# A change to a kernel

A Trainium2 kernel in raw Bass. Each change is traced through the code before it is run; then its result is given, and at the end why.

## The inputs

The reference program's inputs, by name, type and shape:

~~~text
x: float32 [32, 32, 256]
ctx_512: float32 [32, 257, 128]
L0_xattn_Wq: float32 [256, 256]
L0_xattn_bq: float32 [256]
L0_xattn_Wk: float32 [128, 256]
L0_xattn_bk: float32 [256]
L0_xattn_Wv: float32 [128, 256]
L0_xattn_bv: float32 [256]
L0_xattn_Wo: float32 [256, 256]
L0_xattn_bo: float32 [256]
L0_attn_gain: float32 []
L0_attn_w_q: float32 [256, 256]
L0_attn_w_k: float32 [256, 256]
L0_attn_w_v: float32 [256, 256]
L0_attn_w_o: float32 [256, 256]
L0_ffn_gate_w: float32 [8, 256]
L0_ffn_beta: float32 [8]
L0_ffn_gate_proj_w: float32 [8, 256, 512]
L0_ffn_up_proj_w: float32 [8, 256, 512]
L0_ffn_down_proj_w: float32 [8, 512, 256]
L0_ffn_shared_gate_w: float32 [1, 256, 512]
L0_ffn_shared_up_w: float32 [1, 256, 512]
L0_ffn_shared_down_w: float32 [1, 512, 256]
~~~

## The kernel

This version passes the check below. Parts that the changes do not touch are left out, as marked.

~~~python
import concourse.bass as bass
from concourse import mybir
from contextlib import ExitStack
F32 = mybir.dt.float32
F32R = mybir.dt.float32r
F16 = mybir.dt.float16
I32 = mybir.dt.int32
U32 = mybir.dt.uint32
ALU = mybir.AluOpType
ACT = mybir.ActivationFunctionType
AX = mybir.AxisListType
B, S, E = 32, 32, 256
LK, C = 257, 128
H, D = 16, 16
NE, M = 8, 512
P = 128
TOK = B * S
NT = TOK // P
SPT = P // S
G = 4
CB = 8
NCH = B // CB
CT = CB * S
LKP = LK + 1
TILES = (2 * TOK + NE * (P - 1)) // P
LN_EPS = 1e-5
MP_EPS = 1e-4
MP_MIX = 0.5 / (0.5 ** 2 + 0.5 ** 2) ** 0.5
ATT_SHIFT = -20.0
VW = S + 1
def perceiver_kernel(nc, a, out, xs_dram, ys_dram):
    ctx = ExitStack()
    with ctx:
        def sb(name, shape, dt=F32, stack=ctx):
            return stack.enter_context(nc.sbuf_tensor(name, shape, dt))
        def sem(name):
            return ctx.enter_context(nc.semaphore(name))
        bank = [ctx.enter_context(nc.psum_tensor(f"bank{i}", [P, 512], F32)) for i in range(8)]
        ident = sb("ident", [P, P])
        ident16 = sb("ident16", [P, P], F16)
        head_mask = sb("head_mask", [P, 8, 16])
        quad_mask = sb("quad_mask", [P, 4])
        tri = sb("tri", [P, P])
        ones = sb("ones", [P, P])
        iota_i = sb("iota_i", [P, 32], I32)
        iota_f = sb("iota_f", [P, 32])
        eps_ln = sb("eps_ln", [P, 1])
        shift_c = sb("shift_c", [P, 1])
        x = sb("x", [P, NT, E])
        xn = sb("xn", [P, NT, E])
        xnT = sb("xnT", [P, 2, TOK])
        acc = sb("acc", [P, NT, E])
        ln_st = sb("ln_st", [P, NT, 6])
        ln_mv = sb("ln_mv", [P, NT, 2])
        ln_rs = sb("ln_rs", [P, NT])
        wq = sb("wq", [P, 2, E])
# ... lines 57 to 116 left out
        bd = [sb(f"bd{i}", [P, 4, P], F32, sbk) for i in range(2)]
        rden = [sb(f"rden{i}", [P, 4], F32, sbk) for i in range(2)]
        oT = sb("oT", [P, 2, TOK], F32, sbk)
        sbk.close()
        sc = ExitStack()
        wdn = sb("wdn", [P, NE, 4, E], F32, sc)
        xrow = [sb(f"xrow{i}", [P, E], F32, sc) for i in range(2)]
        xT = [sb(f"xT{i}", [P, 2, P], F32, sc) for i in range(2)]
        sg = [sb(f"sg{i}", [P, M], F32, sc) for i in range(2)]
        hid = [sb(f"hid{i}", [P, M], F32, sc) for i in range(2)]
        hT = [sb(f"hT{i}", [P, 4, P], F32, sc) for i in range(2)]
        yrow = [sb(f"yrow{i}", [P, E], F32, sc) for i in range(2)]
        yg = [sb(f"yg{i}", [P, 2, E], F32, sc) for i in range(2)]
        lg = sb("lg", [P, NT, NE], F32, sc)
        sel = sb("sel", [P, NT, NE], F32, sc)
        top = sb("top", [P, NT, 8], F32, sc)
        tidx = sb("tidx", [P, NT, 8], U32, sc)
        tix = sb("tix", [P, 2, NT], F32, sc)
        oh = sb("oh", [P, 2, NT, NE], F32, sc)
        both = sb("both", [P, NT, NE], F32, sc)
        tmp = sb("tmp", [P, 2, NT, NE], F32, sc)
        gate = sb("gate", [P, 2, NT], F32, sc)
        before = sb("before", [P, NE, NT + 1], F32, sc)
# ... lines 140 to 144 left out
        tend = sb("tend", [P, NE + 1], F32, sc)
        cmpj = sb("cmpj", [P, 24, NE], F32, sc)
        te_f = sb("te_f", [P, 24], F32, sc)
        te_i = sb("te_i", [P, 24], I32, sc)
        sl_f = sb("sl_f", [P, 2, NT], F32, sc)
        sl_i = sb("sl_i", [P, 2, NT], I32, sc)
        sb("spacer", [P, 128], F32, sc)
        wgu = sb("wgu", [P, NE, 2, 2, M], F32, sc)
        sgu = sb("sgu", [P, 2, 2, M], F32, sc)
        sdn = sb("sdn", [P, 4, E], F32, sc)
        sc.close()
        def s_(names):
            return [sem(n) for n in names.split()]
        ld_x, ld_w, ld_m, ld_b, ld_s, ld_e, ld_d, zero_row, xs_zero = s_("ld_x ld_w ld_m ld_b ld_s ld_e ld_d zero_row xs_zero")
        ld_c = s_("ld_c0 ld_c1")
        pool_k, pool_c, dve_c, act_c = s_("pool_k pool_c dve_c act_c")
        ln_stat, ln_dev, ln_rows, ln_tr, ln_outA, ln_outV = s_("ln_stat ln_dev ln_rows ln_tr ln_outA ln_outV")
        res_bias = sem("res_bias")
        wkt_ps, wkt_ok, cl_ok, gwt_ok = s_("wkt_ps wkt_ok cl_ok gwt_ok")
        w4_sq, w4_rt, w4_n, w4_ps, w4_ok = s_("w4_sq w4_rt w4_n w4_ps w4_ok")
        Q_ps, q_out, q_his, q_los = s_("Q_ps q_out q_his q_los")
        QP_ps, qp_his, qp_los = s_("QP_ps qp_his qp_los")
        C_ps, c_his, c_los = s_("C_ps c_his c_los")
        V_ps, v_his, v_los = s_("V_ps v_his v_los")
        S_ps, mx, mxb, nmx, KB_ps, kb_out, exps, p_his, p_los, p_last = s_("S_ps mx mxb nmx KB_ps kb_out exps p_his p_los p_last")
        T_ps, t_out, U_ps, u_out = s_("T_ps t_out U_ps u_out")
        VL_ps, vl_out, heads_ok, CC_ps, cc_out, WO_ps, x2_ok = s_("VL_ps vl_out heads_ok CC_ps cc_out WO_ps x2_ok")
        QK_ps, qk_out, sq_ok, ss_ok, rt_ok, VT_ps, vt_out = s_("QK_ps qk_out sq_ok ss_ok rt_ok VT_ps vt_out")
        qkn_ok, qbA, qbP, SB_ps, exb, bd_ok, OB_ps, o_out, W2_ps, x3_ok = s_("qkn_ok qbA qbP SB_ps exb bd_ok OB_ps o_out W2_ps x3_ok")
        LG_ps, both_ok, RK_ps, gl_ok, ge_ok, te_ok, slot_ok, scat = s_("LG_ps both_ok RK_ps gl_ok ge_ok te_ok slot_ok scat")
        row_in, y_st, g_in = s_("row_in0 row_in1"), s_("y_st0 y_st1"), s_("g_in0 g_in1")
        XT_ps, xt_out, G_ps, GU_ps, silu_ok, hid_ok, HT_ps, ht_out, Y_ps, y_out = s_("XT_ps xt_out G_ps GU_ps silu_ok hid_ok HT_ps ht_out Y_ps y_out")
        o_ok, stored = s_("o_ok stored")
        N_SMALL, N_BIAS = 7, 4
        x_rows = a["x"].rearrange("b s e -> (b s) e").rearrange("(t p) e -> p t e", p=P)
        out_rows = out.rearrange("b s e -> (b s) e").rearrange("(t p) e -> p t e", p=P)
        c_rows = a["ctx_512"][:, 0:256, :].rearrange("b (t p) c -> p b t c", p=P)
        ps_s = bank[0:4]
        ps_t = bank[4:6]
        ps_x = bank[6]
        ps_u = bank[7]
        def wait(eng, s, v):
            if not isinstance(v, int) or v > 0:
                eng.wait_ge(s, v)
        def heads(v):
            return v.rearrange("p (h d) -> p h d", d=D)
        with nc.Block() as block:
            @block.sync
            def _(sp):
                sp.dma_start(x[:, 0:4, :], x_rows[:, 0:4, :]).then_inc(ld_x, 16)
                sp.dma_start(x[:, 4:8, :], x_rows[:, 4:8, :]).then_inc(ld_x, 16)
                sp.dma_start(wk[:, :], a["L0_xattn_Wk"]).then_inc(ld_w, 16)
                sp.dma_start(wq[:, :, :], a["L0_xattn_Wq"].rearrange("(k p) n -> p k n", p=P)).then_inc(ld_w, 16)
                sp.dma_start(wv[:, :], a["L0_xattn_Wv"]).then_inc(ld_w, 16)
                for dst, name in ((bq, "bq"), (bk, "bk")):
                    sp.dma_start(dst[:, :], a["L0_xattn_" + name].rearrange("(k p) -> p k", p=P), allow_slow_non_contiguous=True).then_inc(ld_w, 16)
                def context(c, h):
                    b0 = c * CB + 4 * h
                    for t in range(2):
                        sp.dma_start(cin[h][:, :, t, :], c_rows[:, bass.ds(b0, 4), t, :]).then_inc(ld_c[h], 16)
                    sp.dma_start(crow[h][:, :, :], a["ctx_512"][bass.ds(b0, 4), 256:257, :].rearrange("b a c -> a b c")).then_inc(ld_c[h], 16)
                context(0, 0)
                context(0, 1)
                sp.dma_start(last_all[:, :], a["ctx_512"][:, 256, :]).then_inc(ld_m, 16)
                sp.dma_start(gw[:, :], a["L0_ffn_gate_w"]).then_inc(ld_m, 16)
                for n, w in enumerate(("w_q", "w_k", "w_v", "w_o")):
                    sp.dma_start(wraw[:, n, :, :], a["L0_attn_" + w].rearrange("(o p) n -> p o n", p=P)).then_inc(ld_m, 16)
                sp.dma_start(wo[:, :, :], a["L0_xattn_Wo"].rearrange("(k p) n -> p k n", p=P)).then_inc(ld_m, 16)
                with sp.Fori(0, NCH - 1) as i:
                    for h in range(2):
                        sp.wait_ge(C_ps, i * CB + 4 * (h + 1))
                        context(i + 1, h)
                sp.wait_ge(WO_ps, NT)
                sp.dma_start(sgu[:, 0, :, :], a["L0_ffn_shared_gate_w"].rearrange("a (k p) m -> p (a k) m", p=P)).then_inc(ld_s, 16)
                sp.dma_start(sgu[:, 1, :, :], a["L0_ffn_shared_up_w"].rearrange("a (k p) m -> p (a k) m", p=P)).then_inc(ld_s, 16)
                sp.dma_start(sdn[:, :, :], a["L0_ffn_shared_down_w"].rearrange("a (k p) n -> p (a k) n", p=P)).then_inc(ld_s, 16)
                for e in range(NE):
                    sp.dma_start(wgu[:, e, 0, :, :], a["L0_ffn_gate_proj_w"][e].rearrange("(k p) m -> p k m", p=P)).then_inc(ld_e, 16)
                    sp.dma_start(wgu[:, e, 1, :, :], a["L0_ffn_up_proj_w"][e].rearrange("(k p) m -> p k m", p=P)).then_inc(ld_e, 16)
                sp.wait_ge(W2_ps, NT)
                for e in range(NE):
                    sp.dma_start(wdn[:, e, :, :], a["L0_ffn_down_proj_w"][e].rearrange("(k p) n -> p k n", p=P)).then_inc(ld_d, 16)
                def rows_in(n, s):
                    sp.dma_start(xrow[s][:, :], xs_dram[bass.ds(n * P, P), :]).then_inc(row_in[s], 16)
                def rows_out(n, s):
                    sp.wait_ge(y_out, n + 1 + NT)
                    sp.dma_start(ys_dram[bass.ds(n * P, P), :], yrow[s][:, :]).then_inc(y_st[s], 16)
                sp.wait_ge(scat, 16 * 2 * NT)
                rows_in(0, 0)
                rows_in(1, 1)
                for k in range(TILES):
                    if k + 2 < TILES:
                        sp.wait_ge(XT_ps, k + 1)
                        rows_in(k + 2, k % 2)
                    rows_out(k, k % 2)
                for t in range(NT):
                    sp.wait_ge(o_ok, t + 1)
                    sp.dma_start(out_rows[:, t, :], acc[:, t, :]).then_inc(stored, 16)
                sp.wait_ge(stored, 16 * NT)
            @block.gpsimd
            def _(pool):
                n = [0]
                def link(ins):
                    n[0] += 1
                    ins.then_inc(pool_c, 1)
                    pool.wait_ge(pool_c, n[0])
                for ap, v in ((ones, 1.0), (ident, 0.0), (tri, 1.0), (quad_mask, 1.0), (eps_ln, LN_EPS), (shift_c, ATT_SHIFT)):
                    link(pool.memset(ap[:, :], v))
                link(pool.memset(head_mask[:, :, :], 1.0))
# ... lines 254 to 261 left out
                link(pool.affine_select(out=quad_mask[:, :], in_=quad_mask[:, :], compare_op=ALU.is_ge, fill=0.0,
                                        base=S - 1, pattern=[[S, 4]], channel_multiplier=-1))
                link(pool.affine_select(out=tri[:, :], in_=tri[:, :], compare_op=ALU.is_ge, fill=0.0,
                                        base=-1, pattern=[[1, P]], channel_multiplier=-1))
                pool.iota(iota_i[:, :], pattern=[[1, 32]], base=0, channel_multiplier=0).then_inc(pool_k, 1)
                pool.dma_start(bv[:, :], a["L0_xattn_bv"].partition_broadcast(P)).then_inc(ld_b, 16)
                pool.dma_start(bo[:, :], a["L0_xattn_bo"].partition_broadcast(P)).then_inc(ld_b, 16)
                pool.dma_start(beta[:, :], a["L0_ffn_beta"].partition_broadcast(P)).then_inc(ld_b, 16)
                pool.dma_start(gain[:, :], a["L0_attn_gain"].partition_broadcast(P)).then_inc(ld_b, 16)
                pool.memset(acc[:, 0, :], 0.0).then_inc(zero_row, 1)
                pool.wait_ge(zero_row, 1)
                for j in range(TILES):
                    pool.dma_start(xs_dram[j * P:(j + 1) * P, :], acc[:, 0, :]).then_inc(xs_zero, 16)
                pool.wait_ge(ln_rows, NT)
                pool.wait_ge(ld_b, 16 * N_BIAS)
                for t in range(NT):
                    pool.tensor_tensor(out=x[:, t, :], in0=x[:, t, :], in1=bo[:, :], op=ALU.add).then_inc(res_bias, 1)
                def split(c, j):
                    g = c * CB + j
                    pool.wait_ge(exps, g * G + G)
                    wait(pool, T_ps, (g - 1) * 2)
                    pool.tensor_copy(stats[:, bass.ds(g, 1), 1, :],
                                     prob[j % 4][:, :, 256:257].rearrange("p g a -> p a g")).then_inc(p_last, 1)
                    pool.tensor_scalar(out=p_hi[j % 2][:, :, :], in0=prob[j % 4][:, :, 0:256], scalar1=1.0, scalar2=0.0,
                                       op0=ALU.mult, op1=ALU.add).then_inc(p_his, 1)
                    pool.wait_ge(p_his, g + 1)
                    pool.tensor_tensor(out=p_lo[j % 2][:, :, :], in0=prob[j % 4][:, :, 0:256], in1=p_hi[j % 2][:, :, :],
                                       op=ALU.subtract).then_inc(p_los, 1)
# ... lines 290 to 298 left out
                for t in range(NT):
                    pool.wait_ge(qkn_ok, t + 1)
                    wait(pool, SB_ps, 2 * (t - 1))
                    for b in (2, 3):
                        last = pool.tensor_scalar(out=qb[t % 2][:, :, b, :], in0=qn[t % 2][:, :].rearrange("p (h n) -> p h n", h=2),
                                                  scalar1=quad_mask[:, b:b + 1], scalar2=1.0, op0=ALU.mult, op1=ALU.mult)
                    last.then_inc(qbP, 1)
                pool.wait_ge(slot_ok, 1)
                pool.wait_ge(xs_zero, 16 * TILES)
                for t in range(NT):
                    for r in range(2):
                        pool.indirect_dma_start(xs_dram, bass.IndirectOffsetOnAxis(ap=sl_i[:, r, t:t + 1], axis=0),
                                                xn[:, t, :], None).then_inc(scat, 16)
                pool.wait_ge(y_st[0], 16 * (TILES // 2 + 1))
                pool.wait_ge(y_st[1], 16 * (TILES // 2))
                for t in range(NT):
                    wait(pool, o_ok, t - 1)
                    for r in range(2):
                        pool.indirect_dma_start(yg[t % 2][:, r, :], None, ys_dram,
                                                bass.IndirectOffsetOnAxis(ap=sl_i[:, r, t:t + 1], axis=0)).then_inc(g_in[t % 2], 16)
            @block.scalar
            def _(act):
                def copy(o, i):
                    return act.activation(o, i, ACT.Copy)
                def layer_norm(k, banks):
                    act.wait_ge(ln_stat, k + 1)
                    act.activation(ln_rs[:, :], ln_mv[:, :, 1], ACT.Sqrt, bias=eps_ln[:, 0:1]).then_inc(ln_dev, 1)
                    for h in range(2):
                        act.wait_ge(ln_tr, 4 * k + 2 * h + 1)
                        copy(xnT[:, 0, h * 512:(h + 1) * 512], banks[2 * h][:, :]).then_inc(ln_outA, 1)
                act.wait_ge(pool_k, 1)
                layer_norm(0, bank)
                act.wait_ge(w4_sq, 1)
# ... lines 332 to 338 left out
                def q_hi_(c):
                    act.wait_ge(q_out, 2 * c + 2)
                    copy(q_hi[:, :, :], q_f[:, :, :]).then_inc(q_his, 1)
                def c_hi_(c, j):
                    g = c * CB + j
                    act.wait_ge(C_ps, g + 1)
                    wait(act, S_ps, 2 * (g - 3))
                    copy(cT_hi[j % 4][:, 0:LK], ps_x[:, 0:LK]).then_inc(c_his, 1)
                def v_hi_(c, j):
                    g = c * CB + j
                    act.wait_ge(V_ps, g + 1)
                    copy(v_hi[j][:, :, :], ps_x[:, :].rearrange("p (t n) -> p t n", t=2)).then_inc(v_his, 1)
                def qp_view(t, p):
                    g, h0 = p // 2, 2 * (p % 2)
                    return t[:, :, g, h0:h0 + 2, :].rearrange("f b h q -> f h b q")
                def qp_hi_(c, p):
                    act.wait_ge(QP_ps, c * CB + p + 1)
                    if p == 0:
                        wait(act, S_ps, 2 * CB * c)
                    copy(qp_view(qp_hi, p), ps_s[p % 4][:, :].rearrange("f (h b q) -> f h b q", h=2, b=CB)).then_inc(qp_his, 1)
                def exp_(c, j, half):
                    n = c * CB + j
                    act.wait_ge(nmx, 2 * n + half + 1)
                    if half == 0:
                        wait(act, p_los, n - 3)
                        wait(act, p_last, n - 3)
                    for g in (2 * half, 2 * half + 1):
                        act.activation(prob[j % 4][:, g, :], ps_s[g][:, 0:LK], ACT.Exp, bias=negmax[j % 4][:, g:g + 1],
                                       accum_out=stats[:, bass.ds(n, 1), 0, g:g + 1]).then_inc(exps, 1)
                def step(c, j, ahead):
                    if j + 2 < CB:
                        exp_(c, j + 2, 0)
                    if j + 3 < CB:
                        c_hi_(c, j + 3)
                    if j + 2 < CB:
                        exp_(c, j + 2, 1)
                    if j + 3 < CB:
                        v_hi_(c, j + 3)
# ... lines 377 to 435 left out
                act.wait_ge(gl_ok, 1)
                act.activation(gate[:, :, :], gate[:, :, :], ACT.Exp, scale=-1.0).then_inc(ge_ok, 1)
                def silu(q):
                    s = q % 2
                    act.wait_ge(G_ps, q + 1)
                    wait(act, hid_ok, q - 1)
                    act.activation(sg[s][:, :], bank[2 * s][:, :], ACT.Silu).then_inc(silu_ok, 1)
                def hidden(q):
                    act.wait_ge(HT_ps, q + 1)
                    wait(act, Y_ps, q - 1)
                    copy(hT[q % 2][:, :, :], bank[5][:, :].rearrange("p (k n) -> p k n", k=4)).then_inc(ht_out, 1)
# ... lines 447 to 457 left out
            def _(dve):
                n = [0]
                def link(ins):
                    n[0] += 1
                    ins.then_inc(dve_c, 1)
                    dve.wait_ge(dve_c, n[0])
                def tt(o, i0, i1, op):
                    return dve.tensor_tensor(out=o, in0=i0, in1=i1, op=op)
                def layer_norm(k, banks, ready):
# ... lines 467 to 475 left out
                    for t in range(NT):
                        dve.tensor_scalar(out=xn[:, t, :], in0=x[:, t, :], scalar1=ln_mv[:, t, 0:1], scalar2=ln_rs[:, t:t + 1],
                                          op0=ALU.subtract, op1=ALU.mult).then_inc(ln_rows, 1)
                    for h in range(2):
                        dve.wait_ge(ln_tr, 4 * k + 2 * h + 2)
                        dve.tensor_copy(xnT[:, 1, h * 512:(h + 1) * 512], banks[2 * h + 1][:, :]).then_inc(ln_outV, 1)
                def x_in(t):
                    if t == 0:
                        dve.wait_ge(ld_x, 32)
                layer_norm(0, bank, x_in)
                dve.wait_ge(pool_k, 1)
                dve.tensor_copy(iota_f[:, :], iota_i[:, :]).then_inc(dve_c, 1)
                link(dve.tensor_copy(ident16[:, :], ident[:, :]))
# ... lines 489 to 493 left out
                link(last)
                dve.wait_ge(ld_w, 80)
                link(dve.tensor_copy(wv_hi[:, :], wv[:, :]))
                link(tt(wv_lo[:, :], wv[:, :], wv_hi[:, :].bitcast(F32), ALU.subtract))
# ... lines 498 to 508 left out
                def q_out_(c):
# ... lines 510 to 513 left out
                    for h in range(2):
                        dve.tensor_scalar(out=q_f[:, h, :], in0=ps_u[:, h * CT:(h + 1) * CT], scalar1=bq[:, h:h + 1],
                                          scalar2=float(D) ** -0.5, op0=ALU.add, op1=ALU.mult).then_inc(q_out, 1)
                    dve.wait_ge(q_his, c + 1)
                    tt(q_lo[:, :, :], q_f[:, :, :], q_hi[:, :, :].bitcast(F32), ALU.subtract).then_inc(q_los, 1)
                def c_lo_(c, j):
                    dve.wait_ge(c_his, c * CB + j + 1)
                    tt(cT_lo[j % 4][:, 0:LK], ps_x[:, 0:LK], cT_hi[j % 4][:, 0:LK].bitcast(F32), ALU.subtract).then_inc(c_los, 1)
                def v_lo_(c, j):
                    dve.wait_ge(v_his, c * CB + j + 1)
                    tt(v_lo[j][:, :, :], ps_x[:, :].rearrange("p (t n) -> p t n", t=2), v_hi[j][:, :, :], ALU.subtract).then_inc(v_los, 1)
                def qp_view(t, p):
                    g, h0 = p // 2, 2 * (p % 2)
                    return t[:, :, g, h0:h0 + 2, :].rearrange("f b h q -> f h b q")
                def qp_lo_(c, p):
                    dve.wait_ge(qp_his, c * CB + p + 1)
                    for h in range(2):
                        last = tt(qp_view(qp_lo, p)[:, h, :, :], ps_s[p % 4][:, h * CT:(h + 1) * CT].rearrange("f (b q) -> f b q", b=CB),
                                  qp_view(qp_hi, p)[:, h, :, :].bitcast(F32), ALU.subtract)
                    last.then_inc(qp_los, 1)
# ... lines 534 to 556 left out
                def t_out_(c, j, kt):
                    g = c * CB + j
                    dve.wait_ge(T_ps, 2 * g + kt + 1)
                    wait(dve, U_ps, g - 1)
                    dve.tensor_copy(pT[j % 2][:, kt, :, :].rearrange("p s n -> p (s n)").bitcast(U32),
                                    ps_t[kt][:, :].bitcast(U32)).then_inc(t_out, 1)
# ... lines 563 to 571 left out
                def step(c, j):
                    if j + 2 < CB:
                        max_(c, j + 2, 0)
                    t_out_(c, j, 0)
                    if j + 2 < CB:
                        max_(c, j + 2, 1)
                    t_out_(c, j, 1)
                    if j + 3 < CB:
                        c_lo_(c, j + 3)
                    u_out_(c, j)
                    if j + 3 < CB:
                        v_lo_(c, j + 3)
                def prelude(c, tail):
# ... lines 585 to 606 left out
                    if tail:
                        step(c - 1, CB - 1)
                    step(c, 0)
                    step(c, 1)
                dve.wait_ge(ld_m, 16 * N_SMALL)
                dve.wait_ge(ld_b, 16 * N_BIAS)
                dve.wait_ge(xs_zero, 16 * TILES)
                for w in range(4):
                    tt(wsq[:, 2 * w:2 * w + 2, :], wraw[:, w, :, :], wraw[:, w, :, :], ALU.mult).then_inc(dve_c, 1)
                n[0] += 4
                dve.wait_ge(dve_c, n[0])
                dve.tensor_reduce(wss[:, :, :], wsq.rearrange("p (w o) n -> p w o n", o=2), axis=AX.X, op=ALU.add).then_inc(w4_sq, 1)
                dve.wait_ge(w4_rt, 1)
                link(dve.tensor_scalar(out=wsc[:, :, :], in0=wsc[:, :, :], scalar1=E ** -0.5, scalar2=MP_EPS, op0=ALU.mult, op1=ALU.add))
                link(dve.reciprocal(wsc[:, :, :], wsc[:, :, :]))
                link(dve.tensor_scalar(out=wsc[:, :, :], in0=wsc[:, :, :], scalar1=gain[:, 0:1], scalar2=E ** -0.5, op0=ALU.mult, op1=ALU.mult))
                for w in range(4):
                    for o in range(2):
                        dve.tensor_scalar(out=wraw[:, w, o, :], in0=wraw[:, w, o, :], scalar1=wsc[:, w, o:o + 1], scalar2=None,
                                          op0=ALU.mult).then_inc(w4_n, 1)
                dve.wait_ge(wkt_ps, 2)
                dve.tensor_copy(gwT[:, :, :], bank[5][:, 0:16].rearrange("p (k e) -> p k e", k=2)).then_inc(gwt_ok, 1)
                link(dve.tensor_copy(clT[:, :], bank[5][:, 32:64]))
                dve.tensor_copy(clb[:, :, :], clT[:, :].rearrange("p (b a) -> p b a", a=1).to_broadcast([P, B, S])).then_inc(cl_ok, 1)
                prelude(0, False)
                with dve.Fori(0, NCH - 1) as i:
# ... lines 633 to 648 left out
                for t in range(NT):
                    dve.wait_ge(VL_ps, t + 1)
                    tt(heads(vl[t % 2][:, :]), heads(bank[t % 4][:, 0:E]),
                       sp_tok[:, 1, t, :].rearrange("p (h a) -> p h a", a=1).to_broadcast([P, H, D]), ALU.mult).then_inc(vl_out, 1)
                    dve.wait_ge(vl_out, t + 1)
                    link(tt(acc[:, t, :], acc[:, t, :], vl[t % 2][:, :], ALU.add))
                    link(tt(heads(acc[:, t, :]), heads(acc[:, t, :]),
                            rsum[:, t, :].rearrange("p (h a) -> p h a", a=1).to_broadcast([P, H, D]), ALU.mult))
                    tt(acc[:, t, :], acc[:, t, :], bv[:, :], ALU.add).then_inc(heads_ok, 1)
                dve.wait_ge(res_bias, NT)
                def x2_(t):
                    dve.wait_ge(WO_ps, t + 1)
                    tt(x[:, t, :], x[:, t, :], bank[t % 4][:, 0:E], ALU.add).then_inc(x2_ok, 1)
                    dve.wait_ge(x2_ok, t + 1)
                layer_norm(1, bank, x2_)
                link(dve.memset(vT[:, :, :, S:VW], 1.0))
                link(dve.memset(vT[:, :, B:B + 2, 0:S], 0.0))
                for t in range(NT):
                    dve.wait_ge(sq_ok, t + 1)
                    dve.tensor_reduce(ss[:, t, :], sq[t % 2][:, :].rearrange("p (h d) -> p h d", d=D), axis=AX.X, op=ALU.add).then_inc(ss_ok, 1)
                dve.wait_ge(rt_ok, 1)
                link(dve.tensor_scalar(out=rn[:, :, :], in0=rn[:, :, :], scalar1=D ** -0.5, scalar2=MP_EPS, op0=ALU.mult, op1=ALU.add))
# ... lines 671 to 680 left out
                def mask_(u):
                    dve.wait_ge(exb, u + 1)
                    wait(dve, OB_ps, u - 1)
                    tt(bd[u % 2][:, :, :], ex[u % 2][:, :, :],
                       head_mask[:, :, :].rearrange("p n (a k) -> p a (n k)", a=1).to_broadcast([P, 4, P]), ALU.mult).then_inc(bd_ok, 1)
                def o_(u):
                    t, h = u // 2, u % 2
                    dve.wait_ge(OB_ps, u + 1)
                    blk = bank[4 + u % 4][:, 0:4 * 3 * VW].rearrange("p (b n) -> p b n", b=4)
                    link(dve.reciprocal(rden[u % 2][:, :], blk[:, :, S]))
                    tt(oT[:, h, t * P:(t + 1) * P].rearrange("p (b s) -> p b s", b=4), blk[:, :, 0:S],
                       rden[u % 2][:, :].rearrange("p (b a) -> p b a", a=1).to_broadcast([P, 4, S]), ALU.mult).then_inc(o_out, 1)
                norm_(0)
                norm_(1)
# ... lines 695 to 705 left out
                def x3_(t):
                    dve.wait_ge(W2_ps, t + 1)
                    link(tt(xn[:, t, :], xn[:, t, :], bank[t % 4][:, 0:E], ALU.add))
                    dve.scalar_tensor_tensor(out=x[:, t, :], in0=xn[:, t, :], scalar=MP_MIX, in1=x[:, t, :], op0=ALU.mult,
                                             op1=ALU.add).then_inc(x3_ok, 1)
                    dve.wait_ge(x3_ok, t + 1)
                layer_norm(2, bank, x3_)
# ... lines 713 to 725 left out
                link(last)
                tt(both[:, :, :], oh[:, 0, :, :], oh[:, 1, :, :], ALU.add).then_inc(both_ok, 1)
                for r in range(2):
                    last = tt(tmp[:, r, :, :], oh[:, r, :, :], lg[:, :, :], ALU.mult)
                link(last)
                dve.tensor_reduce(gate[:, :, :], tmp[:, :, :, :], axis=AX.X, op=ALU.add).then_inc(gl_ok, 1)
                link(dve.memset(cz[:, :, 0:1], 0.0))
                link(dve.memset(cm[:, :, :], 1.0))
# ... lines 734 to 744 left out
                link(dve.tensor_scalar(out=sel[:, 1, :], in0=tend[:, 0:NE], scalar1=float(P), scalar2=None, op0=ALU.mult))
                link(tt(slot[:, :, :], before[:, :, 0:NT].rearrange("p e t -> p t e"), sel[:, 1:2, :].to_broadcast([P, NT, NE]), ALU.add))
                link(tt(slot[:, :, :], slot[:, :, :], bank[4][:, 128:192].rearrange("p (t e) -> p t e", t=NT), ALU.add))
                for r in range(2):
                    last = tt(tmp[:, r, :, :], oh[:, r, :, :], slot[:, :, :], ALU.mult)
                link(last)
                link(dve.tensor_reduce(sl_f[:, :, :], tmp[:, :, :, :], axis=AX.X, op=ALU.add))
                dve.tensor_copy(sl_i[:, :, :], sl_f[:, :, :]).then_inc(slot_ok, 1)
                link(tt(cmpj[:, :, :], iota_f[:, 0:24].rearrange("p (j a) -> p j a", a=1).to_broadcast([P, 24, NE]),
                        tend[:, 1:NE + 1].rearrange("p (a e) -> p a e", a=1).to_broadcast([P, 24, NE]), ALU.is_ge))
                link(dve.tensor_reduce(te_f[:, :], cmpj[:, :, :], axis=AX.X, op=ALU.add))
                dve.tensor_scalar(out=te_i[:, :], in0=te_f[:, :], scalar1=float(NE - 1), scalar2=None, op0=ALU.min).then_inc(te_ok, 1)
                dve.wait_ge(ge_ok, 1)
                link(dve.tensor_scalar(out=gate[:, :, :], in0=gate[:, :, :], scalar1=1.0, scalar2=None, op0=ALU.add))
                link(dve.reciprocal(gate[:, :, :], gate[:, :, :]))
                def up(q):
                    s = q % 2
                    dve.wait_ge(silu_ok, q + 1)
                    dve.wait_ge(GU_ps, q + 1)
                    wait(dve, HT_ps, q - 1)
                    tt(hid[s][:, :], sg[s][:, :], bank[2 * s + 1][:, :], ALU.mult).then_inc(hid_ok, 1)
                def xt_(k):
                    dve.wait_ge(XT_ps, k + 1)
                    dve.tensor_copy(xT[k % 2][:, :, :], bank[4][:, 0:256].rearrange("p (k n) -> p k n", k=2)).then_inc(xt_out, 1)
                def y_(q):
                    s = q % 2
                    dve.wait_ge(Y_ps, q + 1)
                    if q < NT:
                        tt(acc[:, q, :], x[:, q, :], bank[6 + s][:, 0:E], ALU.add).then_inc(y_out, 1)
                    else:
                        wait(dve, y_st[s], (q - NT) // 2 * 16)
                        dve.tensor_copy(yrow[s][:, :], bank[6 + s][:, 0:E]).then_inc(y_out, 1)
                up(0)
                for q in range(NT - 1):
                    up(q + 1)
                    y_(q)
                y_(NT - 1)
                xt_(0)
                xt_(1)
                up(NT)
                for k in range(TILES):
                    if k + 2 < TILES:
                        xt_(k + 2)
                    if k + 1 < TILES:
                        up(NT + k + 1)
                    y_(NT + k)
                for t in range(NT):
                    dve.wait_ge(g_in[t % 2], 32 * (t // 2 + 1))
                    link(dve.scalar_tensor_tensor(out=acc[:, t, :], in0=yg[t % 2][:, 0, :], scalar=gate[:, 0, t:t + 1], in1=acc[:, t, :],
                                                  op0=ALU.mult, op1=ALU.add))
                    dve.scalar_tensor_tensor(out=acc[:, t, :], in0=yg[t % 2][:, 1, :], scalar=gate[:, 1, t:t + 1], in1=acc[:, t, :],
                                             op0=ALU.mult, op1=ALU.add).then_inc(o_ok, 1)
            @block.tensor
            def _(pe):
                def mm(o, l, r, first=True, last=True):
                    return pe.matmul(o, l, r, start=first, stop=last)
                def layer_norm(k, banks):
                    for h in range(2):
                        pe.wait_ge(ln_rows, NT * k + 4 * h + 4)
                        for f in range(2):
                            for t in range(4):
                                last = pe.transpose(banks[2 * h + f][:, t * P:(t + 1) * P], xn[:, 4 * h + t, f * P:(f + 1) * P], ident[:, :])
                            last.then_inc(ln_tr, 1)
                pe.wait_ge(pool_k, 1)
                pe.wait_ge(ld_w, 80)
                for k in range(2):
                    last = pe.transpose(bank[4][:, k * P:(k + 1) * P], wk[:, k * P:(k + 1) * P], ident[:, :])
                last.then_inc(wkt_ps, 1)
                layer_norm(0, bank)
                pe.wait_ge(ld_m, 16 * N_SMALL)
                for k in range(2):
                    pe.transpose(bank[5][:, 8 * k:8 * k + 8], gw[:, k * P:(k + 1) * P], ident[0:NE, 0:NE])
                pe.transpose(bank[5][:, 32:64], last_all[:, :], ident[0:B, 0:B]).then_inc(wkt_ps, 1)
                pe.wait_ge(w4_n, 8)
                pe.wait_ge(ln_outA, 2)
# ... lines 820 to 827 left out
                def split3(o, l_hi, l_lo, r_hi, r_lo):
                    mm(o, l_hi, r_hi, True, False)
                    mm(o, l_hi, r_lo, False, False)
                    return mm(o, l_lo, r_hi, False, True)
                def q_(c):
                    wait(pe, u_out, (c - 1) * CB + CB - 2)
                    for h in range(2):
                        for k in range(2):
                            last = mm(ps_u[:, h * CT:(h + 1) * CT], wq[:, k, h * P:(h + 1) * P], xnT[:, k, bass.ds(c * CT, CT)], k == 0, k == 1)
                    last.then_inc(Q_ps, 1)
                def kb_(c):
                    pe.wait_ge(q_out, 2 * c + 2)
                    for t in range(2):
                        for k in range(2):
                            last = mm(ps_u[:, t * H + 8 * k:t * H + 8 * k + 8], q_f[:, k, t * P:(t + 1) * P], bkm[:, k, :])
                    last.then_inc(KB_ps, 1)
                def c_(c, j):
                    if j % 4 == 0:
                        pe.wait_ge(ld_c[j // 4], (c + 1) * 48)
                    wait(pe, v_los, c * CB + j)
                    for t in range(2):
                        pe.transpose(ps_x[:, t * P:(t + 1) * P], cin[j // 4][:, j % 4, t, :], ident[:, :])
                    pe.transpose(ps_x[:, 256:257], crow[j // 4][0:1, j % 4, :], ident[0:1, 0:1]).then_inc(C_ps, 1)
                def v_(c, j):
                    pe.wait_ge(c_his, c * CB + j + 1)
                    pe.wait_ge(c_los, c * CB + j + 1)
                    for t in range(2):
                        k = slice(t * P, (t + 1) * P)
                        last = split3(ps_x[:, t * E:(t + 1) * E], cT_hi[j % 4][:, k], cT_lo[j % 4][:, k], wv_hi[:, :], wv_lo[:, :])
                    last.then_inc(V_ps, 1)
# ... lines 858 to 904 left out
                def step(c, j):
                    if j + 2 < CB:
                        s_half(c, j + 2, 0)
                    t_(c, j, 0)
                    if j + 2 < CB:
                        s_half(c, j + 2, 1)
                    t_(c, j, 1)
                    if j + 3 < CB:
                        c_(c, j + 3)
                    u_(c, j)
                    if j + 3 < CB:
                        v_(c, j + 3)
# ... lines 917 to 1021 left out
                def expert(k):
                    te[k] = pe.value_load(te_i[0:1, k:k + 1], min_val=0, max_val=NE - 1)
                def up_half(q, n):
                    s = q % 2
                    if n == 0:
                        wait(pe, silu_ok, q - 1)
                        if q >= NT:
                            pe.wait_ge(xt_out, q - NT + 1)
                    else:
                        wait(pe, hid_ok, q - 1)
                    for k in range(2):
                        if q < NT:
                            l, r = xnT[:, k, q * P:(q + 1) * P], sgu[:, n, k, :]
                        else:
                            l = xT[s][:, k, :]
                            r = wgu[:, bass.ds(te[q - NT], 1), n, k, :].rearrange("p a m -> p (a m)")
                        last = mm(bank[2 * s + n][:, :], l, r, k == 0, k == 1)
                    last.then_inc(G_ps if n == 0 else GU_ps, 1)
                def hidden(q):
                    pe.wait_ge(hid_ok, q + 1)
                    wait(pe, ht_out, q)
                    for k in range(4):
                        last = pe.transpose(bank[5][:, k * P:(k + 1) * P], hid[q % 2][:, k * P:(k + 1) * P], ident[:, :])
                    last.then_inc(HT_ps, 1)
                def down(q):
                    s = q % 2
                    pe.wait_ge(ht_out, q + 1)
                    wait(pe, y_out, q - 1)
                    for k in range(4):
                        if q < NT:
                            r = sdn[:, k, :]
                        else:
                            r = wdn[:, bass.ds(te[q - NT], 1), k, :].rearrange("p a m -> p (a m)")
                        last = mm(bank[6 + s][:, 0:E], hT[s][:, k, :], r, k == 0, k == 3)
                    last.then_inc(Y_ps, 1)
                def rows(k):
                    pe.wait_ge(row_in[k % 2], (k // 2 + 1) * 16)
                    wait(pe, xt_out, k)
                    for f in range(2):
                        last = pe.transpose(bank[4][:, f * P:(f + 1) * P], xrow[k % 2][:, f * P:(f + 1) * P], ident[:, :])
                    last.then_inc(XT_ps, 1)
                pe.wait_ge(ld_s, 16 * 3)
                up_half(0, 0)
                up_half(0, 1)
                pe.wait_ge(both_ok, 1)
                mm(bank[4][:, 64:128], ones[:, :], both[:, :, :].rearrange("p t e -> p (t e)"))
# ... lines 1068 to 1078 left out
                rows(1)
                pe.wait_ge(ld_e, 16 * 2 * NE)
                up_half(NT, 0)
                expert(1)
                up_half(NT, 1)
                pe.wait_ge(ld_d, 16 * NE)
                for k in range(TILES):
                    q = NT + k
# ... lines 1087 to 1096 left out
_INS = ['x', 'ctx_512', 'L0_xattn_Wq', 'L0_xattn_bq', 'L0_xattn_Wk', 'L0_xattn_bk', 'L0_xattn_Wv', 'L0_xattn_bv',
# ... lines 1098 to 1100 left out
def kernel(**inputs):
# ... lines 1102 to 1105 left out
    nc = _bacc.Bacc("TRN2", target_bir_lowering=False, num_devices=1)
    arrays, aps = {}, {}
    for name in _INS:
        v = _np.ascontiguousarray(inputs[name])
        if v.ndim == 0:
            v = v.reshape(1)
        arrays[f"in_{name}"] = v
        aps[name] = nc.dram_tensor(f"in_{name}", v.shape, _mybir.dt.from_np(v.dtype), kind="ExternalInput").ap()
    out = nc.dram_tensor("out_0", (B, S, E), F32, kind="ExternalOutput").ap()
    xs = nc.dram_tensor("routed_rows", [TILES * P, E], F32).ap()
    ys = nc.dram_tensor("expert_rows", [TILES * P, E], F32).ap()
    perceiver_kernel(nc, aps, out, xs, ys)
    r = _run(nc, [arrays], core_ids=[0])
    return r.results[0]["out_0"]
~~~

## The check

Each version is built for the chip and then run in the instruction-level simulator with its race detector on. The run must end, and the outputs must be finite and agree with the reference within bounds. A version can fail by a data race, a semaphore race, a deadlock, NaN or inf, wrong values, a read of memory that it has not written, or a refusal by the build. The simulator fills memory that was never written with NaN and refuses most reads of bytes that still belong to an earlier tile. The race detector takes semaphore waits and drains, with what follows from them, as order. Queue order serves between TensorE's matmuls and transposes, except in the row-tile case below; on another engine it does not order a compute instruction's write after an earlier compute instruction's read, whatever the distance. It also counts as data races, when nothing orders them, two engines on one PSUM bank and 32-partition quadrant, reads included; two matmuls from different row tiles of one tiling mode into one bank and quadrant; and two Pool instructions in which different Q7 cores both read or both write the same 16 partitions, the cores being counted from each operand's start partition. A wait on an engine's compute instruction covers its earlier compute instructions. Most reads of SBUF or PSUM bytes last written under another tensor's name are refused, padding included.

## Change 1, to the kernel above

~~~diff
--- before.py
+++ after.py
@@ -28,7 +28,9 @@
 MP_MIX = 0.5 / (0.5 ** 2 + 0.5 ** 2) ** 0.5
 ATT_SHIFT = -20.0
 VW = S + 1
-def perceiver_kernel(nc, a, out, xs_dram, ys_dram):
+RW = E + 8
+NR = 4
+def perceiver_kernel(nc, a, out, xs_dram):
     ctx = ExitStack()
     with ctx:
         def sb(name, shape, dt=F32, stack=ctx):
@@ -47,7 +49,9 @@
         eps_ln = sb("eps_ln", [P, 1])
         shift_c = sb("shift_c", [P, 1])
         x = sb("x", [P, NT, E])
-        xn = sb("xn", [P, NT, E])
+        xrows = sb("xrows", [P, NT, RW])
+        xn = xrows[:, :, 0:E]
+        pad_row = sb("pad_row", [P, RW])
         xnT = sb("xnT", [P, 2, TOK])
         acc = sb("acc", [P, NT, E])
         ln_st = sb("ln_st", [P, NT, 6])
@@ -120,13 +124,14 @@
         sbk.close()
         sc = ExitStack()
         wdn = sb("wdn", [P, NE, 4, E], F32, sc)
-        xrow = [sb(f"xrow{i}", [P, E], F32, sc) for i in range(2)]
+        xrow = [sb(f"xrow{i}", [P, RW], F32, sc) for i in range(NR)]
+        ghit = [sb(f"ghit{i}", [P, 2], F32, sc) for i in range(2)]
+        gsel = [sb(f"gsel{i}", [P, 1], F32, sc) for i in range(2)]
         xT = [sb(f"xT{i}", [P, 2, P], F32, sc) for i in range(2)]
         sg = [sb(f"sg{i}", [P, M], F32, sc) for i in range(2)]
         hid = [sb(f"hid{i}", [P, M], F32, sc) for i in range(2)]
         hT = [sb(f"hT{i}", [P, 4, P], F32, sc) for i in range(2)]
         yrow = [sb(f"yrow{i}", [P, E], F32, sc) for i in range(2)]
-        yg = [sb(f"yg{i}", [P, 2, E], F32, sc) for i in range(2)]
         lg = sb("lg", [P, NT, NE], F32, sc)
         sel = sb("sel", [P, NT, NE], F32, sc)
         top = sb("top", [P, NT, 8], F32, sc)
@@ -155,7 +160,7 @@
         sc.close()
         def s_(names):
             return [sem(n) for n in names.split()]
-        ld_x, ld_w, ld_m, ld_b, ld_s, ld_e, ld_d, zero_row, xs_zero = s_("ld_x ld_w ld_m ld_b ld_s ld_e ld_d zero_row xs_zero")
+        ld_x, ld_w, ld_m, ld_b, ld_s, ld_e, ld_d, xs_pad = s_("ld_x ld_w ld_m ld_b ld_s ld_e ld_d xs_pad")
         ld_c = s_("ld_c0 ld_c1")
         pool_k, pool_c, dve_c, act_c = s_("pool_k pool_c dve_c act_c")
         ln_stat, ln_dev, ln_rows, ln_tr, ln_outA, ln_outV = s_("ln_stat ln_dev ln_rows ln_tr ln_outA ln_outV")
@@ -172,12 +177,13 @@
         QK_ps, qk_out, sq_ok, ss_ok, rt_ok, VT_ps, vt_out = s_("QK_ps qk_out sq_ok ss_ok rt_ok VT_ps vt_out")
         qkn_ok, qbA, qbP, SB_ps, exb, bd_ok, OB_ps, o_out, W2_ps, x3_ok = s_("qkn_ok qbA qbP SB_ps exb bd_ok OB_ps o_out W2_ps x3_ok")
         LG_ps, both_ok, RK_ps, gl_ok, ge_ok, te_ok, slot_ok, scat = s_("LG_ps both_ok RK_ps gl_ok ge_ok te_ok slot_ok scat")
-        row_in, y_st, g_in = s_("row_in0 row_in1"), s_("y_st0 y_st1"), s_("g_in0 g_in1")
+        row_in = s_("row_in0 row_in1 row_in2 row_in3")
+        g_hit, g_sel, added, info_ok = s_("g_hit g_sel added info_ok")
         XT_ps, xt_out, G_ps, GU_ps, silu_ok, hid_ok, HT_ps, ht_out, Y_ps, y_out = s_("XT_ps xt_out G_ps GU_ps silu_ok hid_ok HT_ps ht_out Y_ps y_out")
-        o_ok, stored = s_("o_ok stored")
+        stored = sem("stored")
         N_SMALL, N_BIAS = 7, 4
         x_rows = a["x"].rearrange("b s e -> (b s) e").rearrange("(t p) e -> p t e", p=P)
-        out_rows = out.rearrange("b s e -> (b s) e").rearrange("(t p) e -> p t e", p=P)
+        out_rows = out[0:TOK, :].rearrange("(t p) e -> p t e", p=P)
         c_rows = a["ctx_512"][:, 0:256, :].rearrange("b (t p) c -> p b t c", p=P)
         ps_s = bank[0:4]
         ps_t = bank[4:6]
@@ -210,6 +216,9 @@
                 for n, w in enumerate(("w_q", "w_k", "w_v", "w_o")):
                     sp.dma_start(wraw[:, n, :, :], a["L0_attn_" + w].rearrange("(o p) n -> p o n", p=P)).then_inc(ld_m, 16)
                 sp.dma_start(wo[:, :, :], a["L0_xattn_Wo"].rearrange("(k p) n -> p k n", p=P)).then_inc(ld_m, 16)
+                sp.wait_ge(pool_k, 2)
+                sp.dma_start(xs_dram.rearrange("(j p) e -> p j e", p=P),
+                             pad_row[:, :].rearrange("p (a e) -> p a e", a=1).to_broadcast([P, TILES, RW])).then_inc(xs_pad, 16)
                 with sp.Fori(0, NCH - 1) as i:
                     for h in range(2):
                         sp.wait_ge(C_ps, i * CB + 4 * (h + 1))
@@ -224,22 +233,21 @@
                 sp.wait_ge(W2_ps, NT)
                 for e in range(NE):
                     sp.dma_start(wdn[:, e, :, :], a["L0_ffn_down_proj_w"][e].rearrange("(k p) n -> p k n", p=P)).then_inc(ld_d, 16)
-                def rows_in(n, s):
-                    sp.dma_start(xrow[s][:, :], xs_dram[bass.ds(n * P, P), :]).then_inc(row_in[s], 16)
-                def rows_out(n, s):
-                    sp.wait_ge(y_out, n + 1 + NT)
-                    sp.dma_start(ys_dram[bass.ds(n * P, P), :], yrow[s][:, :]).then_inc(y_st[s], 16)
-                sp.wait_ge(scat, 16 * 2 * NT)
-                rows_in(0, 0)
-                rows_in(1, 1)
-                for k in range(TILES):
-                    if k + 2 < TILES:
-                        sp.wait_ge(XT_ps, k + 1)
-                        rows_in(k + 2, k % 2)
-                    rows_out(k, k % 2)
-                for t in range(NT):
-                    sp.wait_ge(o_ok, t + 1)
+                def rows_in(n):
+                    sp.dma_start(xrow[n % NR][:, :], xs_dram[n * P:(n + 1) * P, :]).then_inc(row_in[n % NR], 16)
+                for t in range(NT):
+                    sp.wait_ge(y_out, t + 1)
                     sp.dma_start(out_rows[:, t, :], acc[:, t, :]).then_inc(stored, 16)
+                    if t == NT // 2:
+                        sp.wait_ge(scat, 16 * 2 * NT)
+                        for n in range(NR):
+                            rows_in(n)
+                for n in range(NR, TILES):
+                    sp.wait_ge(XT_ps, n - NR + 1)
+                    sp.wait_ge(g_hit, n - NR + 1)
+                    sp.wait_ge(added, 16 * (n - NR + 1))
+                    rows_in(n)
+                sp.wait_ge(added, 16 * TILES)
                 sp.wait_ge(stored, 16 * NT)
             @block.gpsimd
             def _(pool):
@@ -268,10 +276,9 @@
                 pool.dma_start(bo[:, :], a["L0_xattn_bo"].partition_broadcast(P)).then_inc(ld_b, 16)
                 pool.dma_start(beta[:, :], a["L0_ffn_beta"].partition_broadcast(P)).then_inc(ld_b, 16)
                 pool.dma_start(gain[:, :], a["L0_attn_gain"].partition_broadcast(P)).then_inc(ld_b, 16)
-                pool.memset(acc[:, 0, :], 0.0).then_inc(zero_row, 1)
-                pool.wait_ge(zero_row, 1)
-                for j in range(TILES):
-                    pool.dma_start(xs_dram[j * P:(j + 1) * P, :], acc[:, 0, :]).then_inc(xs_zero, 16)
+                pool.iota(xrows[:, :, E:E + 1].bitcast(I32), pattern=[[P, NT], [0, 1]], base=0, channel_multiplier=1).then_inc(pool_k, 1)
+                link(pool.memset(pad_row[:, :], 0.0))
+                pool.iota(pad_row[:, E:E + 1].bitcast(I32), pattern=[[1, 1]], base=TOK, channel_multiplier=1).then_inc(pool_k, 1)
                 pool.wait_ge(ln_rows, NT)
                 pool.wait_ge(ld_b, 16 * N_BIAS)
                 for t in range(NT):
@@ -304,18 +311,18 @@
                                                   scalar1=quad_mask[:, b:b + 1], scalar2=1.0, op0=ALU.mult, op1=ALU.mult)
                     last.then_inc(qbP, 1)
                 pool.wait_ge(slot_ok, 1)
-                pool.wait_ge(xs_zero, 16 * TILES)
+                pool.wait_ge(xs_pad, 16)
+                pool.wait_ge(info_ok, 1)
                 for t in range(NT):
                     for r in range(2):
                         pool.indirect_dma_start(xs_dram, bass.IndirectOffsetOnAxis(ap=sl_i[:, r, t:t + 1], axis=0),
-                                                xn[:, t, :], None).then_inc(scat, 16)
-                pool.wait_ge(y_st[0], 16 * (TILES // 2 + 1))
-                pool.wait_ge(y_st[1], 16 * (TILES // 2))
-                for t in range(NT):
-                    wait(pool, o_ok, t - 1)
-                    for r in range(2):
-                        pool.indirect_dma_start(yg[t % 2][:, r, :], None, ys_dram,
-                                                bass.IndirectOffsetOnAxis(ap=sl_i[:, r, t:t + 1], axis=0)).then_inc(g_in[t % 2], 16)
+                                                xrows[:, t, :], None).then_inc(scat, 16)
+                pool.wait_ge(stored, 16 * NT)
+                for n in range(TILES):
+                    pool.wait_ge(y_out, NT + n + 1)
+                    wait(pool, added, 16 * n)
+                    pool.indirect_dma_start(out, bass.IndirectOffsetOnAxis(ap=xrow[n % NR][:, E:E + 1].bitcast(I32), axis=0),
+                                            yrow[n % 2][:, :], None, compute_op=ALU.add).then_inc(added, 16)
             @block.scalar
             def _(act):
                 def copy(o, i):
@@ -610,7 +617,6 @@
                     step(c, 1)
                 dve.wait_ge(ld_m, 16 * N_SMALL)
                 dve.wait_ge(ld_b, 16 * N_BIAS)
-                dve.wait_ge(xs_zero, 16 * TILES)
                 for w in range(4):
                     tt(wsq[:, 2 * w:2 * w + 2, :], wraw[:, w, :, :], wraw[:, w, :, :], ALU.mult).then_inc(dve_c, 1)
                 n[0] += 4
@@ -750,13 +756,15 @@
                 link(last)
                 link(dve.tensor_reduce(sl_f[:, :, :], tmp[:, :, :, :], axis=AX.X, op=ALU.add))
                 dve.tensor_copy(sl_i[:, :, :], sl_f[:, :, :]).then_inc(slot_ok, 1)
+                dve.wait_ge(ge_ok, 1)
+                link(dve.tensor_scalar(out=gate[:, :, :], in0=gate[:, :, :], scalar1=1.0, scalar2=None, op0=ALU.add))
+                dve.wait_ge(pool_k, 3)
+                dve.tensor_copy(xrows[:, :, E + 1:E + 3], tidx[:, :, 0:2])
+                dve.reciprocal(xrows[:, :, E + 3:E + 5].rearrange("p t r -> p r t"), gate[:, :, :]).then_inc(info_ok, 1)
                 link(tt(cmpj[:, :, :], iota_f[:, 0:24].rearrange("p (j a) -> p j a", a=1).to_broadcast([P, 24, NE]),
                         tend[:, 1:NE + 1].rearrange("p (a e) -> p a e", a=1).to_broadcast([P, 24, NE]), ALU.is_ge))
                 link(dve.tensor_reduce(te_f[:, :], cmpj[:, :, :], axis=AX.X, op=ALU.add))
                 dve.tensor_scalar(out=te_i[:, :], in0=te_f[:, :], scalar1=float(NE - 1), scalar2=None, op0=ALU.min).then_inc(te_ok, 1)
-                dve.wait_ge(ge_ok, 1)
-                link(dve.tensor_scalar(out=gate[:, :, :], in0=gate[:, :, :], scalar1=1.0, scalar2=None, op0=ALU.add))
-                link(dve.reciprocal(gate[:, :, :], gate[:, :, :]))
                 def up(q):
                     s = q % 2
                     dve.wait_ge(silu_ok, q + 1)
@@ -766,14 +774,21 @@
                 def xt_(k):
                     dve.wait_ge(XT_ps, k + 1)
                     dve.tensor_copy(xT[k % 2][:, :, :], bank[4][:, 0:256].rearrange("p (k n) -> p k n", k=2)).then_inc(xt_out, 1)
+                    row = xrow[k % NR]
+                    dve.scalar_tensor_tensor(out=ghit[k % 2][:, :], in0=row[:, E + 1:E + 3], scalar=te_f[:, k:k + 1], in1=row[:, E + 3:E + 5],
+                                             op0=ALU.is_equal, op1=ALU.mult).then_inc(g_hit, 1)
                 def y_(q):
                     s = q % 2
                     dve.wait_ge(Y_ps, q + 1)
                     if q < NT:
                         tt(acc[:, q, :], x[:, q, :], bank[6 + s][:, 0:E], ALU.add).then_inc(y_out, 1)
                     else:
-                        wait(dve, y_st[s], (q - NT) // 2 * 16)
-                        dve.tensor_copy(yrow[s][:, :], bank[6 + s][:, 0:E]).then_inc(y_out, 1)
+                        k = q - NT
+                        dve.tensor_reduce(gsel[s][:, :], ghit[s][:, :], axis=AX.X, op=ALU.add).then_inc(g_sel, 1)
+                        wait(dve, added, 16 * (k - 1))
+                        dve.wait_ge(g_sel, k + 1)
+                        dve.tensor_scalar(out=yrow[s][:, :], in0=bank[6 + s][:, 0:E], scalar1=gsel[s][:, 0:1], scalar2=None,
+                                          op0=ALU.mult).then_inc(y_out, 1)
                 up(0)
                 for q in range(NT - 1):
                     up(q + 1)
@@ -788,12 +803,6 @@
                     if k + 1 < TILES:
                         up(NT + k + 1)
                     y_(NT + k)
-                for t in range(NT):
-                    dve.wait_ge(g_in[t % 2], 32 * (t // 2 + 1))
-                    link(dve.scalar_tensor_tensor(out=acc[:, t, :], in0=yg[t % 2][:, 0, :], scalar=gate[:, 0, t:t + 1], in1=acc[:, t, :],
-                                                  op0=ALU.mult, op1=ALU.add))
-                    dve.scalar_tensor_tensor(out=acc[:, t, :], in0=yg[t % 2][:, 1, :], scalar=gate[:, 1, t:t + 1], in1=acc[:, t, :],
-                                             op0=ALU.mult, op1=ALU.add).then_inc(o_ok, 1)
             @block.tensor
             def _(pe):
                 def mm(o, l, r, first=True, last=True):
@@ -1055,10 +1064,10 @@
                         last = mm(bank[6 + s][:, 0:E], hT[s][:, k, :], r, k == 0, k == 3)
                     last.then_inc(Y_ps, 1)
                 def rows(k):
-                    pe.wait_ge(row_in[k % 2], (k // 2 + 1) * 16)
+                    pe.wait_ge(row_in[k % NR], (k // NR + 1) * 16)
                     wait(pe, xt_out, k)
                     for f in range(2):
-                        last = pe.transpose(bank[4][:, f * P:(f + 1) * P], xrow[k % 2][:, f * P:(f + 1) * P], ident[:, :])
+                        last = pe.transpose(bank[4][:, f * P:(f + 1) * P], xrow[k % NR][:, f * P:(f + 1) * P], ident[:, :])
                     last.then_inc(XT_ps, 1)
                 pe.wait_ge(ld_s, 16 * 3)
                 up_half(0, 0)
@@ -1111,9 +1120,8 @@
             v = v.reshape(1)
         arrays[f"in_{name}"] = v
         aps[name] = nc.dram_tensor(f"in_{name}", v.shape, _mybir.dt.from_np(v.dtype), kind="ExternalInput").ap()
-    out = nc.dram_tensor("out_0", (B, S, E), F32, kind="ExternalOutput").ap()
-    xs = nc.dram_tensor("routed_rows", [TILES * P, E], F32).ap()
-    ys = nc.dram_tensor("expert_rows", [TILES * P, E], F32).ap()
-    perceiver_kernel(nc, aps, out, xs, ys)
+    out = nc.dram_tensor("out_0", (TOK + P, E), F32, kind="ExternalOutput").ap()
+    xs = nc.dram_tensor("routed_rows", [TILES * P, RW], F32).ap()
+    perceiver_kernel(nc, aps, out, xs)
     r = _run(nc, [arrays], core_ids=[0])
-    return r.results[0]["out_0"]
+    return r.results[0]["out_0"][0:TOK].reshape(B, S, E)
~~~

### Trace

1. The hunks in order.
- Constants: `RW = E + 8` = 264, `NR = 4`; the `ys_dram` argument goes.
- SBUF: `xrows` [P, 8, 264] with `xn` as a view of it, and `pad_row` [P, 264].
- `sc` stack: `xrow` becomes 4 slots of 264 columns, `ghit` and `gsel` get 2 slots each, `yg` goes.
- Semaphores: `xs_pad`, `row_in2`, `row_in3`, `g_hit`, `g_sel`, `added`, `info_ok` appear; `zero_row`, `xs_zero`, `y_st`, `g_in`, `o_ok` go.
- `out_rows` becomes a slice of a 2-D output.
- SP: one broadcast store of `pad_row` into `xs_dram`, then new output-store and row-load loops.
- Pool: two iotas and a memset replace the zeroing DMAs; the scatter sends whole `xrows` rows; accumulate DMAs into `out` replace the gathers.
- DVE: one `xs_zero` wait goes, routing data is written into `xrows`, `xt_` adds `ghit`, `y_` adds `gsel` and scaling, the final combine goes.
- PE: `rows` uses modulo 4. Host: output (1152, 256), sliced to 1024 rows.

2. Counts. `TILES` = (2048 + 8·127) // 128 = 3064 // 128 = 23. The 23 padding blocks fill `xs_dram`, 23·128 rows of 264. `te_f` and `te_i` have 24 columns, enough for k = 22.

3. Does SP read `pad_row` after it is complete? Pool's printed order is:
- `pool.iota(iota_i...).then_inc(pool_k, 1)`: count 1.
- `pool.iota(xrows[:, :, E:E + 1]...).then_inc(pool_k, 1)`: count 2.
- `link(pool.memset(pad_row[:, :], 0.0))`: increments `pool_c` only.
- `pool.iota(pad_row[:, E:E + 1]...).then_inc(pool_k, 1)`: count 3.

SP has `sp.wait_ge(pool_k, 2)` and then the DMA whose source is `pad_row`. Could an unseen increment raise these numbers? Lines 254 to 261 are left out, but they precede `iota_i`, and DVE reads `iota_i` after `wait_ge(pool_k, 1)`, so `iota_i` must be the first. DVE's later `wait_ge(pool_k, 3)` agrees with three in all.

4. With `pool_k` at 2, SP knows that the `xrows` iota and earlier Pool compute instructions are complete. It knows nothing of the `pad_row` memset or the iota after it. SP has no earlier wait, and its issued DMAs do not order it after Pool. `pool.wait_ge(pool_c, n[0])` inside `link` orders Pool with itself alone. So the DMA read of `pad_row` is unordered with both Pool writes on every schedule, even where the timing happens to give the right bytes. This is a data race.

5. Removed waits. The old `dve.wait_ge(xs_zero, ...)` protected `acc[:, 0, :]`, which was the zero source. No DMA reads `acc` as zeros now, so that wait is not missed. The scatter has `pool.wait_ge(xs_pad, 16)`, which puts it after the padding store, and the row loads have `sp.wait_ge(scat, 16 * 2 * NT)` = 256.

6. What does the scatter read? `xrows[:, t, :]` is columns 0 to 263. Columns 0 to 255 come from `xn`, 256 from the iota, 257 and 258 from `tidx`, and 259 and 260 from the reciprocal. Columns 261 to 263 have no writer: the diff adds no memset of `xrows`, and no unchanged line can name it. The indirect DMAs therefore copy never-written words. That is a second fault, met at the scatter, well after the padding store.

7. Routing data order. `dve.wait_ge(ge_ok, 1)` precedes the add of 1.0, `link` holds the reciprocal behind it, and `info_ok` on the reciprocal also covers the `tidx` copy before it. Pool waits on `info_ok`. The `xrows` iota and these columns are disjoint bytes. This place closes.

8. Row slots. Loads 0 to 3 go out after the scatter. Load 4 into slot 0 waits `XT_ps` 1, `g_hit` 1 and `added` 16, the three users of row block 0. Load 22 into slot 2 waits 19, 19 and 304. PE waits `row_in[22 % 4]` for (22 // 4 + 1)·16 = 96, and slot 2 has loads 2, 6, 10, 14, 18, 22, six in all. Can this deadlock? `y_` for tile k follows `xt_(k + 2)`, which needs load k + 2, and that needs `added` for tile k − 2 only. No cycle shows in the printed part; PE lines 1087 to 1096 are left out.

9. `ghit` has two slots. How many are live? DVE runs `xt_(0)` (writes `ghit[0]`), `xt_(1)` (writes `ghit[1]`), `up(NT)`, then trip k = 0: `xt_(2)` writes `ghit[0]`, `up(NT + 1)`, `y_(NT)` reduces `ghit[0]`. Tile 0's gates have already been replaced by tile 2's. At k = 10, `xt_(12)` replaces tile 10's values before `y_(18)` reads slot 0. At k = 20, `xt_(22)` replaces tile 20's. Only k = 21 and 22 can keep their own. Tiles 0 to 20 get another tile's gates, which gives wrong sums.

10. Is that reduce ordered after the write it reads? DVE never waits on `g_hit`. For k = 0, `Y_ps` follows `ht_out`, `HT_ps` and `hid_ok` from `up(NT)`, which was issued before `xt_(2)`. The `xt_out` of `xt_(2)` is incremented by the copy ahead of the `ghit` write and does not cover it. The Trainium skill's Vector engine page says the DRAIN does not make a same-engine read-after-write safe. No printed wait orders this pair, which is another data race candidate.

11. `gsel` reuse: `down(NT + k)` waits `y_out` of NT + k − 1, which covers the `tensor_scalar` of tile k − 2, and `Y_ps` carries that to DVE. The next read of `gsel` has `dve.wait_ge(g_sel, k + 1)`. `yrow` has `wait(dve, added, 16 * (k - 1))`, so tile k − 2 is sent before reuse. Both close.

12. Accumulation. `pool.wait_ge(stored, 16 * NT)` puts the base rows in `out` first, and `wait(pool, added, 16 * n)` keeps the accumulates apart, as the skill's DMA page requires. Within one tile the indices are unique: a token enters an expert once, and padding partition p uses 1024 + p. Accumulate is issued from Pool, which that page requires. Rows 1024 to 1151 of `out` are not written before being added to; their initial content is not shown, and the host slices them away.

13. Space. `xrows` and `pad_row` add 256 + 1056 = 1312 bytes per partition. In `sc`, `xrow` adds 2176, `ghit` and `gsel` add 128, and `yg` frees 4096, a fall of 1792. So `wgu` moves down against the `sbk` buffers. Whether it meets a live one depends on allocations in lines 57 to 116 and 140 to 144, which are left out; nothing is concluded.

14. Ranking. The `pad_row` read behind `pool_k` 2 instead of 3 is unordered on every schedule and is met first, before the context loop. The unwritten `xrows` columns come later at the scatter, then the `ghit` overwrite with its unordered read and wrong gates. The forecast is a reported data race, with the unwritten columns or wrong values as the next likely outcome.

Verdict before the run: it fails with a data race (chance of passing: 2 in 100).

### Result

The version failed with a data race.

~~~text
RaceCondition: Single-core race (core 0)
READ(pad_row) without proper synchronization with prior op WRITE(pad_row) which is Pool instruction #25, but this READ is only synchronized with Pool instructions through #24. The current op is SDMA packets on HWDGE queue of SP (qSPDynamicHW) engines 0,1,2,3,4,5,6,7,8,9,10,11,12,13,14,15 (#20 on engine 0).
Prior Instruction I-289 :  PL Memset out=[dt.float32@pad_row_set:[[264, 128], [1, 264]]] mode=Const constant=0  update:S[pool_c]++1
Current Instruction I-73 :  SP DMACopy wait:S[pool_k]>=2 out=[dt.float32@routed_rows_set:[[264, 128], [33792, 23], [1, 264]]] in=[dt.float32@pad_row_set:[[264, 128], [0, 23], [1, 264]]] queue=qSPDynamicHW mode=Copy oob_is_err=True cce_op=AluOpType.bypass single_packet=False ant_dge_precooked=True  update:S[xs_pad]+=16
~~~

## Trying a fix

Steps 3 and 4 found this fault: the SP DMACopy waits S[pool_k]>=2, which covers Pool only through #24, while Memset I-289, Pool #25, writes pad_row. A repair needs count 3. Steps 6, 9, 10, 12 and 13 name further places, mended here; the wgu overlap is only likely.

~~~diff
--- before.py
+++ after.py
@@ -126,5 +126,5 @@
         wdn = sb("wdn", [P, NE, 4, E], F32, sc)
         xrow = [sb(f"xrow{i}", [P, RW], F32, sc) for i in range(NR)]
-        ghit = [sb(f"ghit{i}", [P, 2], F32, sc) for i in range(2)]
+        ghit = [sb(f"ghit{i}", [P, 2], F32, sc) for i in range(NR)]
         gsel = [sb(f"gsel{i}", [P, 1], F32, sc) for i in range(2)]
         xT = [sb(f"xT{i}", [P, 2, P], F32, sc) for i in range(2)]
@@ -154,5 +154,5 @@
         sl_f = sb("sl_f", [P, 2, NT], F32, sc)
         sl_i = sb("sl_i", [P, 2, NT], I32, sc)
-        sb("spacer", [P, 128], F32, sc)
+        sb("spacer", [P, 598], F32, sc)
         wgu = sb("wgu", [P, NE, 2, 2, M], F32, sc)
         sgu = sb("sgu", [P, 2, 2, M], F32, sc)
@@ -217,5 +217,6 @@
                     sp.dma_start(wraw[:, n, :, :], a["L0_attn_" + w].rearrange("(o p) n -> p o n", p=P)).then_inc(ld_m, 16)
                 sp.dma_start(wo[:, :, :], a["L0_xattn_Wo"].rearrange("(k p) n -> p k n", p=P)).then_inc(ld_m, 16)
-                sp.wait_ge(pool_k, 2)
+                sp.wait_ge(pool_k, 3)
+                sp.dma_start(out[TOK:TOK + P, :], pad_row[:, 0:E]).then_inc(stored, 16)
                 sp.dma_start(xs_dram.rearrange("(j p) e -> p j e", p=P),
                              pad_row[:, :].rearrange("p (a e) -> p a e", a=1).to_broadcast([P, TILES, RW])).then_inc(xs_pad, 16)
@@ -249,5 +250,5 @@
                     rows_in(n)
                 sp.wait_ge(added, 16 * TILES)
-                sp.wait_ge(stored, 16 * NT)
+                sp.wait_ge(stored, 16 * (NT + 1))
             @block.gpsimd
             def _(pool):
@@ -277,4 +278,5 @@
                 pool.dma_start(beta[:, :], a["L0_ffn_beta"].partition_broadcast(P)).then_inc(ld_b, 16)
                 pool.dma_start(gain[:, :], a["L0_attn_gain"].partition_broadcast(P)).then_inc(ld_b, 16)
+                link(pool.memset(xrows[:, :, E + 5:RW], 0.0))
                 pool.iota(xrows[:, :, E:E + 1].bitcast(I32), pattern=[[P, NT], [0, 1]], base=0, channel_multiplier=1).then_inc(pool_k, 1)
                 link(pool.memset(pad_row[:, :], 0.0))
@@ -318,5 +320,5 @@
                         pool.indirect_dma_start(xs_dram, bass.IndirectOffsetOnAxis(ap=sl_i[:, r, t:t + 1], axis=0),
                                                 xrows[:, t, :], None).then_inc(scat, 16)
-                pool.wait_ge(stored, 16 * NT)
+                pool.wait_ge(stored, 16 * (NT + 1))
                 for n in range(TILES):
                     pool.wait_ge(y_out, NT + n + 1)
@@ -776,5 +778,5 @@
                     dve.tensor_copy(xT[k % 2][:, :, :], bank[4][:, 0:256].rearrange("p (k n) -> p k n", k=2)).then_inc(xt_out, 1)
                     row = xrow[k % NR]
-                    dve.scalar_tensor_tensor(out=ghit[k % 2][:, :], in0=row[:, E + 1:E + 3], scalar=te_f[:, k:k + 1], in1=row[:, E + 3:E + 5],
+                    dve.scalar_tensor_tensor(out=ghit[k % NR][:, :], in0=row[:, E + 1:E + 3], scalar=te_f[:, k:k + 1], in1=row[:, E + 3:E + 5],
                                              op0=ALU.is_equal, op1=ALU.mult).then_inc(g_hit, 1)
                 def y_(q):
@@ -785,5 +787,6 @@
                     else:
                         k = q - NT
-                        dve.tensor_reduce(gsel[s][:, :], ghit[s][:, :], axis=AX.X, op=ALU.add).then_inc(g_sel, 1)
+                        dve.wait_ge(g_hit, k + 1)
+                        dve.tensor_reduce(gsel[s][:, :], ghit[k % NR][:, :], axis=AX.X, op=ALU.add).then_inc(g_sel, 1)
                         wait(dve, added, 16 * (k - 1))
                         dve.wait_ge(g_sel, k + 1)
~~~

Count 3 covers both writes of pad_row. Four ghit slots and the g_hit wait keep each tile's gates, and the memset fills columns 261 to 263. The extra store makes nine increments of stored, which both waits now count. The spacer gains 1880 bytes, so wgu keeps about its old distance from the stack base; the top of SBUF then rises by about 1312 bytes, and the room for that is not printed. That is the main risk. Chance of passing: 66 in 100.

The patched version passed the check.

The run confirms that the patched version passes; it was not run on a chip. Count 3 cures the reported race and keeps the change. No run tested the `xrows` memset, the `ghit` slots and wait, the store to `out` rows 1024 to 1151 or the `spacer` alone. The `spacer` is a guess at left-out allocations and gives up 1880 bytes per partition; there was room for them. The extra store may be more than needed.

## Why change 1 failed

The deciding rule is the check's: a wait on an engine's compute instruction covers, of that engine's compute instructions, that one and earlier ones only. Before the change Pool filled the source and issued the padding DMAs itself, behind `pool.wait_ge(zero_row, 1)`; moving the store to SP left that order behind.

A chip is exposed too. The Trainium skill's architecture page says engines run in parallel, synchronise only through semaphores, and that unsynced access to one memory is a real hazard.

The trace in hindsight. The forecast was right. Step 4 decided it, on the count of step 3.

The recounts hold: columns 261 to 263 unwritten, tiles 0 to 20 reading the gates of tile k + 2, and load 22 waiting 19, 19 and 304. The faults of steps 6, 9 and 10 were not run, since the first race stopped the version; the patched version has none of them. Steps 8 and 10 rest partly on the left-out PE lines. Step 13 left the overlap with the `sbk` buffers open, and the pass does not settle it, because the patched version also enlarges `spacer`. Nor does it settle step 12's doubt about `out` rows 1024 to 1151, because the patched version writes them first.

To carry over. When a DMA on one engine's queue reads a buffer that another engine fills with several instructions, count the semaphore's increments in issue order, and check that the awaited value cannot be reached before the last writer of that buffer is complete: the increment of that writer, or of a later compute instruction of the same engine, must be counted in it, unless a drain or another wait already gives the order.
